# A change to a kernel

A Trainium2 kernel in raw Bass. Each change is traced through the code before it is run; then its result is given, and at the end why.

## The inputs

From the reference program:

~~~python
kernel_name = 'mk_decoder_postln_d2_seqx_r8_7b1a79'
~~~

The reference program's inputs, by name, type and shape:

~~~text
x: float32 [32, 128, 128]
ctx_1024: float32 [32, 77, 128]
fside_Bx16xSxS2_0: float32 [32, 16, 128, 77]
fside_SxS2_0: float32 [128, 77]
mask_BxS2_bf0: bool [32, 77]
L0_attn_wq: float32 [128, 128]
L0_attn_wk: float32 [128, 128]
L0_attn_wv: float32 [128, 128]
L0_attn_wo: float32 [128, 128]
L0_xattn_Wq1: float32 [8, 128, 16]
L0_xattn_Wk1: float32 [8, 128, 16]
L0_xattn_Wv1: float32 [8, 128, 16]
L0_xattn_Wo1: float32 [128, 128]
L0_xattn_Wq2: float32 [8, 128, 16]
L0_xattn_Wk2: float32 [8, 128, 16]
L0_xattn_Wv2: float32 [8, 128, 16]
L0_xattn_Wo2: float32 [128, 128]
L0_xattn_E1: float32 [64, 128]
L0_xattn_D1: float32 [128, 64]
L0_xattn_E2: float32 [64, 128]
L0_xattn_D2: float32 [128, 64]
L0_xattn_g1: float32 [128]
L0_xattn_b1: float32 [128]
L0_xattn_g2: float32 [128]
L0_xattn_b2: float32 [128]
L0_xattn_g3: float32 [128]
L0_xattn_b3: float32 [128]
L0_ffn_router_w: float32 [8, 128]
L0_ffn_router_bias: float32 [8]
L0_ffn_sw1: float32 [128, 256]
L0_ffn_sw3: float32 [128, 256]
L0_ffn_sw2: float32 [256, 128]
L0_ffn_ew1: float32 [8, 128, 128]
L0_ffn_ew2: float32 [8, 128, 128]
L1_attn_ln_w: float32 [128]
L1_attn_ln_b: float32 [128]
L1_attn_W_in: float32 [128, 512]
L1_attn_conv_w: float32 [256, 1, 4]
L1_attn_conv_b: float32 [256]
L1_attn_W_xproj: float32 [256, 40]
L1_attn_W_dt: float32 [8, 256]
L1_attn_b_dt: float32 [256]
L1_attn_A_log: float32 [256, 16]
L1_attn_D_param: float32 [256]
L1_attn_W_out: float32 [256, 128]
L1_xattn_Wq: float32 [128, 128]
L1_xattn_bq: float32 [128]
L1_xattn_Wk: float32 [128, 128]
L1_xattn_bk: float32 [128]
L1_xattn_Wv: float32 [128, 128]
L1_xattn_bv: float32 [128]
L1_xattn_Wo: float32 [128, 128]
L1_xattn_bo: float32 [128]
L1_ffn_gate_W: float32 [8, 128]
L1_ffn_W_gate: float32 [8, 512, 128]
L1_ffn_W_up: float32 [8, 512, 128]
L1_ffn_W_down: float32 [8, 128, 512]
~~~

## The kernel

This version passes the check below. Parts that the changes do not touch are left out, as marked.

~~~python
from contextlib import ExitStack
import concourse.bass as bass
import numpy as np
from concourse import mybir
F32 = mybir.dt.float32
BF16 = mybir.dt.bfloat16
ALU = mybir.AluOpType
ACT = mybir.ActivationFunctionType
AX_X = mybir.AxisListType.X
P = 128
B = 32
D = 128
GB = 4
NG = B // GB
T = GB * P
# ... lines 16 to 22 left out
    def sb(self, name, shape, dt=F32, ctx=None):
        return (ctx or self.ctx).enter_context(self.nc.sbuf_tensor(name, shape, dt))
# ... lines 25 to 63 left out
LN_SEMS = "st mv lv rs"
def pipeline(eng, slot, shift, n, setup, early, prepare, step, end):
    def body(g, par, left):
        for i in range(shift, n):
            step(g, par, i, left)
            for name, stage in prepare.items():
                if left and slot[name] == i:
                    stage(g + 1, 1 - par)
            for name, stage in early.items():
                if left == 2 and slot[name] == i:
                    stage(g + 2, par)
        for i in range(shift):
            if left:
                step(g + 1, 1 - par, i, left)
# ... lines 78 to 91 left out
def attention(c, tag, cross, W, wsem, wcount, xsem=None, loads=None):
    nc, X, PS = c.nc, c.X, c.PS
# ... lines 94 to 99 left out
    s = c.sems(tag, "xs xTp xT kp rot q k bd vp v z s_ready mx ma d e sm rr ex rTp ptp pt o_ready oT yp yr y2 xw cs cTp cT am rc amg " + LN_SEMS)
    ctx = ExitStack()
    sb = lambda n, sh, dt=F32: c.sb(tag + n, sh, dt, ctx)
    Xs = sb("Xs", [P, GB, D])
    xT = sb("xT", [D, T])
    QM = sb("QM", [D, 2, 4, T] if cross else [D, 2, T])
# ... lines 106 to 108 left out
    R = sb("R", [D, 4, T])
# ... lines 110 to 116 left out
    rT = sb("rT", [D, T])
    one = sb("one", [P, 1])
    oT = sb("oT", [D, T])
    Y = sb("Y", [P, GB, D])
    if cross:
        bqm = sb("bqm", [D, 4])
        XB = sb("XB", [P, GB, D])
        Cs = sb("Cs", [S2, GB, D])
        cT = sb("cT", [D, GB, S2])
        am8 = sb("am8", [P, S2])
        padr = sb("padr", [P, B, S2])
# ... lines 128 to 130 left out
    def bank(i, rows=P, n=512):
        return PS[0:rows, i, 0:n]
# ... lines 133 to 143 left out
    with nc.Block() as block:
        @block.sync
        def _(sp):
            if loads is not None:
                loads(sp)
            if cross:
                sp.dma_start(Cs[:, :, :], c.dram["ctx"][:, 0:GB, :]).then_inc(s["cs"], 16)
                with sp.Fori(1, NG) as g:
                    sp.wait_ge(s["cTp"], g)
                    sp.dma_start(Cs[:, :, :], c.dram["ctx"][:, bass.ds(g * GB, GB), :]).then_inc(s["cs"], 16)
        @block.gpsimd
        def _(pool):
# ... lines 156 to 188 left out
            def body(g, par, left):
                if left:
                    if left == 2:
# ... lines 192 to 194 left out
                if cross:
                    nc.gpsimd.tensor_tensor(XB[:, :, :], group(c, g), W["bo"][:, :].rearrange("p (o d) -> p o d", o=1).to_broadcast([P, GB, D]), ALU.add).then_inc(s["y2"], 1)
# ... lines 197 to 202 left out
        def _(act):
# ... lines 204 to 206 left out
            def x_transposed(g):
                act.wait_ge(s["xTp"], g + 1)
                nc.scalar.copy(xT[:, :], bank(AUX)).then_inc(s["xT"], 1)
            def values(g, par):
                act.wait_ge(s["vp"], g + 1)
                nc.scalar.copy(V[:, par].rearrange("p m (j c) -> p m j c", c=32 + DH)[:, :, :, 0:DH], bank(AUX).rearrange("p (m j d) -> p m j d", j=HG, d=DH)).then_inc(s["v"], 1)
            def context(g):
                act.wait_ge(s["cTp"], g + 1)
                nc.scalar.copy(flat(cT[:, :, :]), bank(AUX, D, GB * S2)).then_inc(s["cT"], 1)
# ... lines 216 to 227 left out
            def slot(g, u, left):
                act.wait_ge(s["ptp"], g * UN + u + 1)
                act.wait_ge(s["o_ready"], g * UN + (u if u else 0))
                nc.scalar.copy(PT[:, u % 2], PS[0:KL, 4:6, :].rearrange("p i (h q) -> p (i h) q", q=P)).then_inc(s["pt"], 1)
                if u + 1 < UN or left:
                    act.wait_ge(s["sm"], g * UN + u)
                    exps(g + (u + 1) // UN, (u + 1) % UN)
            def prelude():
# ... lines 236 to 248 left out
                nc.scalar.copy(PT[:, 0], PS[0:KL, 4:6, :].rearrange("p i (h q) -> p (i h) q", q=P)).then_inc(s["pt"], 1)
                exps(0, 1)
                x_transposed(1)
            def body(g, par, left):
                for u in range(1, UN):
                    slot(g, u, left)
                    if left:
# ... lines 256 to 262 left out
                        elif u == 6:
                            values(g + 1, 1 - par)
                act.wait_ge(s["rTp"], g + 1)
                nc.scalar.copy(rT[:, :], bank(AUX)).then_inc(s["rc"], 1)
                if left:
                    slot(g + 1, 0, left)
                if left == 2:
# ... lines 270 to 272 left out
        def _(dve):
            def less_max(g, par, u):
# ... lines 275 to 280 left out
                if not (isinstance(g, int) and g == 0 and u < 2):
# ... lines 282 to 328 left out
            def body(g, par, left):
                for u in range(2, UN):
# ... lines 331 to 333 left out
                    else:
# ... lines 335 to 337 left out
                        if left:
                            less_max(g + 1, 1 - par, 0)
                    if left:
# ... lines 341 to 343 left out
                        elif u <= 4:
# ... lines 345 to 348 left out
                if left:
# ... lines 350 to 352 left out
                dve.wait_ge(s["yp"], g + 1)
                if cross:
                    dve.wait_ge(s["y2"], g + 1)
# ... lines 356 to 358 left out
                if left:
                    less_max(g + 1, 1 - par, 2)
                    sums(g + 1, 1)
                    if left == 2 and not cross:
# ... lines 363 to 366 left out
        def _(pe):
# ... lines 368 to 372 left out
            def transpose_context(g):
                pe.wait_ge(s["cs"], g * 16 + 16)
                pe.wait_ge(s["xT"], g + 1)
                for b in range(GB):
                    ins = nc.tensor.transpose(PS[0:D, AUX, b * S2:(b + 1) * S2], Cs[:, b, :], c.identf[0:S2, 0:S2])
# ... lines 378 to 401 left out
            def score(g, par, u):
# ... lines 403 to 406 left out
                if not (isinstance(g, int) and g == 0 and u < 2):
# ... lines 408 to 446 left out
            def body(g, par, left):
                for u in range(1, UN):
# ... lines 449 to 452 left out
                    elif left:
                        score(g + 1, 1 - par, u + 2 - UN)
                    if left:
# ... lines 456 to 462 left out
                        elif u <= 4:
                            project(g + 1, u - 1)
                        elif u == 5:
                            project_values(g + 1)
                    if u == UN - 1:
                        pe.wait_ge(s["ex"], g + 1)
                        if left:
# ... lines 470 to 474 left out
                if left:
# ... lines 476 to 481 left out
                ins.then_inc(s["yp"], 1)
                if left:
                    outputs(g + 1, 1 - par, 0)
                if left == 2:
# ... lines 486 to 490 left out
def linear_attention_block(c, W, wsem, wcount, out):
    nc, X, PS = c.nc, c.X, c.PS
# ... lines 493 to 496 left out
    LANES = 2
    NI = NG // LANES
# ... lines 499 to 503 left out
    class Lane:
        def __init__(self, i):
            sb = lambda n, sh, dt=F32: c.sb(f"x{i}_" + n, sh, dt, ctx)
            self.i = i
            self.s = c.sems(f"x{i}_", "ys cs cTp cT yTp yT q kv vs mx d e sm rc pk pq a bda sTp sT bm tt o y2 n b "
                            "d1 hs d2 x " + LN_SEMS)
            self.Y = sb("Y", [P, GB, D])
            self.Y2 = sb("Y2", [P, GB, D])
            self.YT = sb("YT", [D, T])
            self.Cs = sb("Cs", [S2, GB, D])
# ... lines 514 to 520 left out
            self.sT = sb("sT", [D, T])
            self.TT = sb("TT", [P, 2, GB * 4, W16])
            self.hs = sb("hs", [HID, T])
            self.ln = {k: (v if k in ("half", "eps") else sb("ln_" + k, v.shape)) for k, v in c.ln.items()}
        def bank(self, k, r=P):
            return PS[0:r, 4 * self.i + k, :]
# ... lines 527 to 531 left out
    def run(eng, setup, stages):
        setup()
        with eng.Fori(0, NI) as g:
# ... lines 535 to 537 left out
    with nc.Block() as block:
        @block.sync
        def _(sp):
            for L in lanes:
                sp.dma_start(L.Cs[:, :, :], c.dram["ctx"][:, L.i * GB:(L.i + 1) * GB, :]).then_inc(L.s["cs"], 16)
            with sp.Fori(1, NI) as g:
                for L in lanes:
                    sp.wait_ge(L.s["cTp"], g)
                    sp.dma_start(L.Cs[:, :, :], c.dram["ctx"][:, bass.ds((g * LANES + L.i) * GB, GB), :]).then_inc(L.s["cs"], 16)
        @block.gpsimd
        def _(pool):
# ... lines 549 to 561 left out
            def rows(L, g):
                pool.wait_ge(L.s["y2"], g * 4 + 4)
# ... lines 564 to 566 left out
            with pool.Fori(0, NI - 1) as g:
# ... lines 568 to 570 left out
            for stage in stages + [rstd(4)]:
                for L in lanes:
                    stage(L, NI - 1)
        @block.scalar
        def _(act):
            def setup():
                act.wait_ge(wsem, wcount)
                act.wait_ge(wp, 2)
                nc.scalar.copy(M[:, :, :], PS[:, 0, 0:2 * D].rearrange("p (i d) -> p i d", i=2)).then_inc(ws, 1)
            def context(L, g):
                act.wait_ge(L.s["cTp"], g + 1)
                nc.scalar.copy(flat(L.cT[:, :, :]), L.bank(2)[:, 0:GB * S2]).then_inc(L.s["cT"], 1)
            def y_transposed(k):
                def stage(L, g):
                    act.wait_ge(L.s["yTp"], g * 3 + k)
                    if k < 3:
                        nc.scalar.copy(L.YT[:, :].rearrange("p (b w a) -> p b w a", b=GB, w=W8), L.bank(3).rearrange("p (b a w) -> p b w a", b=GB, w=W8)).then_inc(L.s["yT"], 1)
                    else:
                        nc.scalar.copy(L.YT[:, :], L.bank(3)).then_inc(L.s["yT"], 1)
                return stage
            def values(k):
                def stage(L, g):
                    act.wait_ge(L.s["kv"], g * 2 + k)
                    nc.scalar.copy(flat(L.V[0:KL[k], :, :]), L.bank(2, KL[k])).then_inc(L.s["vs"], 1)
# ... lines 595 to 601 left out
            def softmax_transposed(k):
                def stage(L, g):
                    act.wait_ge(L.s["sTp"], g * 2 + k)
                    nc.scalar.copy(L.sT[:, :], L.bank(3)).then_inc(L.s["sT"], 1)
# ... lines 606 to 612 left out
        def _(dve):
# ... lines 614 to 646 left out
            def residual(k, done, bk):
                def stage(L, g):
                    dve.wait_ge(L.s[done], g * (1 if k == 3 else 2) + (1 if k == 3 else k))
                    nc.vector.tensor_tensor(flat(L.Y2[:, :, :]), L.bank(bk), flat(L.Y[:, :, :]), ALU.add).then_inc(L.s["y2"], 1)
                    dve.wait_ge(L.s["y2"], g * 4 + k)
# ... lines 652 to 665 left out
            def outer_sum(L, g):
                dve.wait_ge(L.s["b"], g * 3 + 3)
                nc.vector.tensor_tensor(L.Y2[:, :, :], L.Y[:, :, :], group(c, g * LANES + L.i), ALU.add).then_inc(L.s["y2"], 1)
                dve.wait_ge(L.s["y2"], g * 4 + 4)
# ... lines 670 to 675 left out
        def _(pe):
# ... lines 677 to 680 left out
            def context(L, g):
                pe.wait_ge(L.s["cs"], g * 16 + 16)
                transposes(L, 2, L.Cs, "cTp", S2)
# ... lines 684 to 779 left out
def routed_ffn(c, W, wsem, wcount, out):
    nc, X, PS = c.nc, c.X, c.PS
# ... lines 782 to 785 left out
    s = c.sems("f_", "xs xTp xT lg h1 h3 ex sg h t y0 acc0 ep ge ey acc x " + LN_SEMS)
    ctx = ExitStack()
    sb = lambda n, sh, dt=F32: c.sb("f_" + n, sh, dt, ctx)
    Xs = sb("Xs", [P, GB, D])
    xT = sb("xT", [D, 2, T])
    sg = sb("sg", [P, SC, T])
    hs = sb("hs", [P, SC, T])
# ... lines 793 to 800 left out
    G = sb("G", [P, 2, T])
    Acc = sb("Acc", [P, 2, GB, D])
    ln = c.ln
    bank = lambda i, r=P: PS[0:r, i, :]
    bc = lambda ap: ap.rearrange("p (n o) -> p n o", o=1).to_broadcast([P, GB, NE])
    SR = TOP2 + 14
    def first(g, e):
        return isinstance(g, int) and g == 0 and e < 2
    with nc.Block() as block:
        @block.gpsimd
        def _(pool):
            def rows(g, par):
                if not isinstance(g, int) or g > 0:
# ... lines 814 to 817 left out
            pipeline(pool, SLOT, SH, NE, lambda: None, {"rows": rows}, {}, lambda g, par, e, left: None, {"rstd": rstd})
        @block.scalar
        def _(act):
            def x_copy(g, par):
                act.wait_ge(s["xTp"], g + 1)
                nc.scalar.copy(xT[:, par, :], bank(0)).then_inc(s["xT"], 1)
# ... lines 824 to 828 left out
            def step(g, par, e, left):
                act.wait_ge(s["ep"], g * NE + e + 1)
                if not first(g, e):
# ... lines 832 to 835 left out
        def _(dve):
# ... lines 837 to 863 left out
                        step(nc.vector.tensor_tensor(t["key"][:, :, :], t["key"][:, :, :], bc(den[:, 3, :]), ALU.mult))
                        step(nc.vector.tensor_tensor(comb[:, par], t["ss"][:, :, :], t["key"][:, :, :], ALU.add))
                        assert k == SR
                return stage
            def product(g, par):
                dve.wait_ge(s["sg"], g + 1)
                dve.wait_ge(s["h3"], g + 1)
                nc.vector.tensor_tensor(hs[:, :, :], PS[:, 0:2, :], sg[:, :, :], ALU.mult).then_inc(s["h"], 1)
            def start(g, par):
                dve.wait_ge(s["y0"], g + 1)
                nc.vector.tensor_tensor(flat(Acc[:, par]), bank(2), flat(group(c, g)), ALU.add).then_inc(s["acc0"], 1)
            def step(g, par, e, left):
                dve.wait_ge(s["ey"], g * NE + e + 1)
                dve.wait_ge(s["acc0"] if e == 0 else s["acc"], g + 1 if e == 0 else g * NE + e)
                for b in range(GB):
                    ins = nc.vector.scalar_tensor_tensor(Acc[:, par, b, :], PS[:, 4 + e % 2, b * D:(b + 1) * D], comb[:, par, b, e:e + 1], Acc[:, par, b, :], ALU.mult, ALU.add)
                ins.then_inc(s["acc"], 1)
            def stats(g, par):
                dve.wait_ge(s["acc"], g * NE + NE)
                ln_stats(dve, nc, Acc[:, par], ln, s, g + 1)
            def norm(g, par):
                ln_apply(dve, nc, group(c, g), Acc[:, par], ln, s, g + 1, s["x"])
            pipeline(dve, SLOT, SH, NE, lambda: dve.wait_ge(wsem, wcount), {},
                     {"product": product, "route1": route(1), "route2": route(2), "route3": route(3), "route4": route(4), "start": start}, step,
                     {"stats": stats, "norm": norm})
        @block.tensor
        def _(pe):
            def transpose(g, par):
                pe.wait_ge(s["xs"], g + 1)
                if not isinstance(g, int) or g > 0:
                    pe.wait_ge(s["h"], g)
                for b in range(GB):
                    ins = nc.tensor.transpose(PS[:, 0, b * P:(b + 1) * P], Xs[:, b, :], c.identf[:, :])
                ins.then_inc(s["xTp"], 1)
            def gate(g, par):
                pe.wait_ge(s["xT"], g + 1)
                for b in range(GB):
                    ins = nc.tensor.matmul(PS[:, 1, b * NE:(b + 1) * NE], xT[:, par, b * P:(b + 1) * P], W["rw"][:, :], start=True, stop=True)
                ins.then_inc(s["lg"], 1)
                if not isinstance(g, int) or g > 0:
                    pe.wait_ge(s["acc0"], g)
                for i in range(SC):
                    ins = nc.tensor.matmul(bank(2 + i), W["sw1"][:, i * P:(i + 1) * P], xT[:, par, :], start=True, stop=True)
                ins.then_inc(s["h1"], 1)
            def other(g, par):
                pe.wait_ge(s["ex"], g + 1)
                for i in range(SC):
                    ins = nc.tensor.matmul(bank(i), W["sw3"][:, i * P:(i + 1) * P], xT[:, par, :], start=True, stop=True)
                ins.then_inc(s["h3"], 1)
            def shared(g, par):
                pe.wait_ge(s["h"], g + 1)
                for b in range(GB):
                    for i in range(SC):
                        ins = nc.tensor.matmul(PS[:, 2, b * D:(b + 1) * D], hs[:, i, b * P:(b + 1) * P], W["sw2"][:, i, :], start=(i == 0), stop=(i == SC - 1))
                ins.then_inc(s["y0"], 1)
            def hidden(g, par, e):
                if not first(g, e):
                    pe.wait_ge(s["ge"], g * NE + e - 1)
                nc.tensor.matmul(bank(6 + e % 2), W["ew1"][:, e, :], xT[:, par, :], start=True, stop=True).then_inc(s["ep"], 1)
            def step(g, par, e, left):
                if isinstance(g, int) and g == 0 and e == 0:
                    hidden(0, 0, 0)
                    hidden(0, 0, 1)
                pe.wait_ge(s["ge"], g * NE + e + 1)
                if not first(g, e):
                    pe.wait_ge(s["acc"], g * NE + e - 1)
                for b in range(GB):
                    ins = nc.tensor.matmul(PS[:, 4 + e % 2, b * D:(b + 1) * D], G[:, e % 2, b * P:(b + 1) * P], W["ew2"][:, e, :], start=True, stop=True)
                ins.then_inc(s["ey"], 1)
                if e + 2 < NE:
                    hidden(g, par, e + 2)
                elif left:
                    hidden(g + 1, 1 - par, e + 2 - NE)
            pipeline(pe, SLOT, SH, NE, lambda: pe.wait_ge(wsem, wcount), {"x_T": transpose}, {"gate": gate, "other": other, "shared": shared}, step, {})
    c.end_phase(ctx)
PHASES[3] = routed_ffn
def state_space(c, W, wsem, wcount, out):
    nc, X, PS = c.nc, c.X, c.PS
    CH, NS, DC = 2, 16, 4
    NI = NS * CH
# ... lines 944 to 950 stand in the diff
    Xn = sb("Xn", [P, GB, D])
    xnT = sb("xnT", [D, GB, DC - 1 + P])
    Wc = sb("Wc", [D, DC, CH * P])
    U2 = sb("U2", [P, 2, CH, T])
    SZ = sb("SZ", [P, 2, CH, T])
    DT = sb("DT", [P, 2, CH, T])
    DU = sb("DU", [P, 2, CH, T])
    hi = sb("hi", [96, 2, T], BF16)
    E1 = sb("E1", [P, CH, T])
    E2 = sb("E2", [P, CH, T])
    L = sb("L", [P, CH, T])
    YG = sb("YG", [P, CH, T])
    dtr = sb("dtr", [8, T])
# ... lines 964 to 970 stand in the diff
    ln, iln = c.ln, {k: (c.sb("m_i" + k, v.shape, F32, ctx) if k not in ("half", "eps") else v) for k, v in c.ln.items()}
    bank = lambda i, r=P: PS[0:r, i, :]
    bl = lambda ap: ap.rearrange("p (b l) -> p b l", b=GB)
    AUX = (7, 0)
    SLOT = {"gated": 3, "output": 0, "residual": 5, "rstd": 4, "norm": 7, "project_z": 8, "z_copy": 9, "project_x": 10, "silus": 13, "dt_b_c": 14,
            "parts": 19, "rest": 21, "middle": 23, "last": 23, "dt": 21, "dt_bias": 25, "one_more": 28, "logs": 28,
            "rounding": 28, "softplus": 28, "inputs": 28, "inner_stats": 11, "inner_rstd": 12, "inner_norm": 15, "xn_T": 23, "xn_copy": 25}
    def first(g, i, depth):
        return isinstance(g, int) and g == 0 and i < depth
    with nc.Block() as block:
        @block.sync
        def _(sp):
            sp.dma_start(Wc[:, :, :], c.dram["w4_cwr"]).then_inc(s["cw"], 16)
        @block.gpsimd
        def _(pool):
            def setup():
                nc.gpsimd.memset(xnT[:, :, 0:DC - 1], 0.0).then_inc(s["xp0"], 1)
                nc.gpsimd.memset(dA[:, :, :, 0:1], 0.0).then_inc(s["z0"], 1)
                pool.wait_ge(wsem, wcount)
                pool.wait_ge(s["cw"], 16)
                nc.gpsimd.tensor_tensor(Wc[:, :, :], Wc[:, :, :], W["win"][:, 0:CH * P].rearrange("p (o e) -> p o e", o=1).to_broadcast([D, DC, CH * P]), ALU.mult).then_inc(s["wc"], 1)
            def inner_norm(g, par):
                ln_rstd(pool, nc, iln, si, g + 1)
# ... lines 994 to 1006 stand in the diff
        @block.scalar
        def _(act):
            def setup():
                act.wait_ge(wsem, wcount)
                act.wait_ge(s["xp0"], 1)
                act.wait_ge(s["z0"], 1)
                nc.scalar.activation(A[:, :, :], W["alog"][:, :, :], ACT.Exp).then_inc(s["A"], 1)
                act.wait_ge(s["A"], 1)
                nc.scalar.activation(A[:, :, :], A[:, :, :], ACT.Copy, scale=-1.0).then_inc(s["A"], 1)
                act.wait_ge(s["A"], 2)
            def normalised(g, par):
                act.wait_ge(s["xnp"], g + 1)
                nc.scalar.activation(xnT[:, :, DC - 1:DC - 1 + P], bl(bank(0)), ACT.Identity, scale=W["lnw"][:, 0:1], bias=W["lnb"][:, 0:1]).then_inc(s["xnT"], 1)
            def z_copied(g, par):
                for ch in range(CH):
                    act.wait_ge(s["z"], g * CH + ch + 1)
                    nc.scalar.copy(SZ[:, par, ch, :], bank(AUX[ch])).then_inc(s["zc"], 1)
            def silus(g, par):
                for ch in range(CH):
                    act.wait_ge(s["xpc"], g * CH + ch + 1)
                    nc.scalar.activation(U2[:, par, ch, :], bank(AUX[ch]), ACT.Silu, bias=W["cb"][:, ch:ch + 1]).then_inc(s["u"], 1)
                act.wait_ge(s["zc"], g * CH + CH)
                nc.scalar.activation(SZ[:, par], SZ[:, par], ACT.Silu).then_inc(s["sz"], 1)
                nc.scalar.preload_act_table_set("natural_log_exp_and_others")
            def parts(g, par):
                act.wait_ge(s["dtp"], g + 1)
                nc.scalar.copy(dtr[:, :], bank(7, 8)).then_inc(s["dtr"], 1)
                act.wait_ge(s["bcp"], g + 1)
                nc.scalar.copy(hi[:, par, :], bank(0, 96)).then_inc(s["hi"], 1)
            def step_sizes(g, par):
                for ch in range(CH):
                    act.wait_ge(s["dv"], g * CH + ch + 1)
                    nc.scalar.activation(DT[:, par, ch, :], bank(AUX[ch]), ACT.Identity, bias=W["bdt"][:, ch:ch + 1]).then_inc(s["ab"], 1)
                act.wait_ge(s["ab"], g * 3 + 2)
                nc.scalar.activation(L[:, :, :], DT[:, par], ACT.Abs).then_inc(s["ab"], 1)
                act.wait_ge(s["ab"], g * 3 + 3)
                nc.scalar.activation(E1[:, :, :], L[:, :, :], ACT.Exp, scale=-1.0).then_inc(s["e"], 1)
            def logs(g, par):
                act.wait_ge(s["w"], g + 1)
                nc.scalar.activation(L[:, :, :], E2[:, :, :], ACT.Ln).then_inc(s["l"], 1)
            def step(g, par, i, left):
                n, ch = i // CH, i % CH
                if i == 0:
                    act.wait_ge(s["dt"], g + 1)
                if not first(g, i, ND):
                    act.wait_ge(s["h"], g * NI + i - ND + 1)
                nc.scalar.activation(dA[:, i % ND, :, 1:P], bl(DT[:, par, ch, :])[:, :, 1:P], ACT.Exp, scale=A[:, ch, n:n + 1]).then_inc(s["dA"], 1)
                if ch == 0:
                    act.wait_ge(s["C"], g * NS + n + 1)
# ... lines 1056 to 1061 stand in the diff
            def setup():
                dve.wait_ge(wsem, wcount)
                dve.wait_ge(s["xp0"], 1)
                dve.wait_ge(s["z0"], 1)
            def stats(g, par):
                ln_stats(dve, nc, group(c, g), iln, si, g + 1)
            def normalise(g, par):
                ln_apply_fused(dve, nc, Xn, group(c, g), iln, si, g + 1, s["n"])
            def rest(g, par):
                dve.wait_ge(s["hi"], g + 1)
                nc.vector.tensor_tensor(R[:, :], bank(0, 96), hi[:, par, :], ALU.subtract).then_inc(s["r"], 1)
            def middle(g, par):
                dve.wait_ge(s["r"], g * 2 + 1)
                nc.vector.tensor_copy(hi[32:64, par, :], R[32:64, :]).then_inc(s["sp"], 1)
                nc.vector.tensor_copy(hi[64:96, par, :], R[64:96, :]).then_inc(s["sp"], 1)
            def last(g, par):
                dve.wait_ge(s["sp"], g * 3 + 2)
                nc.vector.tensor_tensor(R[64:96, :], R[64:96, :], hi[64:96, par, :], ALU.subtract).then_inc(s["r"], 1)
                dve.wait_ge(s["r"], g * 2 + 2)
                nc.vector.tensor_copy(hi[64:96, par, :], R[64:96, :]).then_inc(s["sp"], 1)
            def one_more(g, par):
                dve.wait_ge(s["e"], g + 1)
                nc.vector.tensor_scalar(E2[:, :, :], E1[:, :, :], 1.0, None, ALU.add).then_inc(s["w"], 1)
            def rounding(g, par):
                dve.wait_ge(s["w"], g + 1)
                nc.vector.scalar_tensor_tensor(E1[:, :, :], E2[:, :, :], -1.0, E1[:, :, :], ALU.add, ALU.subtract).then_inc(s["t"], 1)
            def softplus(g, par):
                dve.wait_ge(s["l"], g + 1)
                nc.vector.scalar_tensor_tensor(DT[:, par], DT[:, par], 0.0, L[:, :, :], ALU.max, ALU.add).then_inc(s["m"], 1)
                dve.wait_ge(s["m"], g + 1)
                dve.wait_ge(s["t"], g + 1)
                nc.vector.tensor_tensor(DT[:, par], DT[:, par], E1[:, :, :], ALU.subtract).then_inc(s["dt"], 1)
            def step(g, par, i, left):
# ... lines 1095 to 1109 stand in the diff
                    nc.vector.scalar_tensor_tensor(YG[:, ch, :], U2[:, par, ch, :], W["dp"][:, ch:ch + 1], bank(5 + ch), ALU.mult, ALU.add).then_inc(s["y1"], 1)
                dve.wait_ge(s["y1"], g * 2 + 2)
                nc.vector.tensor_tensor(YG[:, :, :], YG[:, :, :], SZ[:, par], ALU.mult).then_inc(s["y2"], 1)
            def residual(g, par):
                dve.wait_ge(s["yp"], g + 1)
                nc.vector.scalar_tensor_tensor(flat(Xn[:, :, :]), flat(group(c, g)), 2.0, bank(7), ALU.mult, ALU.add).then_inc(s["r2"], 1)
                dve.wait_ge(s["r2"], g + 1)
                ln_stats(dve, nc, Xn, ln, s, g + 1)
            def norm(g, par):
                ln_apply_fused(dve, nc, group(c, g), Xn, ln, s, g + 1, s["x"])
            pipeline(dve, SLOT, SH, NI, setup, {"inner_stats": stats, "inner_norm": normalise},
                     {"rest": rest, "middle": middle, "last": last, "one_more": one_more, "rounding": rounding, "softplus": softplus}, step,
                     {"gated": gated, "residual": residual, "norm": norm})
        @block.tensor
        def _(pe):
            def setup():
                pe.wait_ge(wsem, wcount)
                pe.wait_ge(s["wc"], 1)
            def transposed(g, par):
                pe.wait_ge(s["n"], g + 1)
                if not isinstance(g, int) or g > 0:
                    pe.wait_ge(s["ab"], g * 3)
                for b in range(GB):
                    ins = nc.tensor.transpose(PS[:, 0, b * P:(b + 1) * P], Xn[:, b, :], c.identf[:, :])
                ins.then_inc(s["xnp"], 1)
            def project_z(g, par):
                pe.wait_ge(s["xnT"], g + 1)
                for ch in range(CH):
                    nc.tensor.matmul(bank(AUX[ch]), W["win"][:, (CH + ch) * P:(CH + ch + 1) * P], xnT[:, :, DC - 1:DC - 1 + P], start=True, stop=True).then_inc(s["z"], 1)
            def project_x(g, par):
                for ch in range(CH):
                    pe.wait_ge(s["zc"], g * CH + ch + 1)
                    for k in range(DC):
                        ins = nc.tensor.matmul(bank(AUX[ch]), Wc[:, k, ch * P:(ch + 1) * P], xnT[:, :, k:k + P], start=(k == 0), stop=(k == DC - 1))
                    ins.then_inc(s["xpc"], 1)
            def dt_b_c(g, par):
                pe.wait_ge(s["u"], g * CH + CH)
                for ch in range(CH):
                    ins = nc.tensor.matmul(bank(7, 8), W["wxd"][:, ch, :], U2[:, par, ch, :], start=(ch == 0), stop=(ch == CH - 1))
                ins.then_inc(s["dtp"], 1)
                for ch in range(CH):
                    ins = nc.tensor.matmul(bank(0, 96), W["wxb"][:, ch, :], U2[:, par, ch, :], start=(ch == 0), stop=(ch == CH - 1))
                ins.then_inc(s["bcp"], 1)
            def step_sizes(g, par):
                pe.wait_ge(s["dtr"], g + 1)
                for ch in range(CH):
                    if ch == 1:
                        pe.wait_ge(s["r"], g * 2 + 1)
                    nc.tensor.matmul(bank(AUX[ch]), W["wdt"][:, ch * P:(ch + 1) * P], dtr[:, :], start=True, stop=True).then_inc(s["dv"], 1)
            def spread(g, par, n):
# ... lines 1160 to 1166 stand in the diff
            def step(g, par, i, left):
                n, ch = i // CH, i % CH
                if isinstance(g, int) and g == 0 and i == 0:
                    spread(0, 0, 0)
                    spread(0, 0, 1)
                if n == 0 and not (isinstance(g, int) and g == 0):
                    pe.wait_ge(s["y1"], g * 2 - 1 + ch)
                pe.wait_ge(s["hC"], g * NI + i + 1)
                nc.tensor.matmul(bank(5 + ch), c.identf[:, :], hC[:, i % ND, :], start=(n == 0), stop=(n == NS - 1)).then_inc(s["yacc"], 1)
                if ch == 0:
                    if n + 2 < NS:
                        spread(g, par, n + 2)
                    elif left:
                        spread(g + 1, 1 - par, n + 2 - NS)
            def output(g, par):
                pe.wait_ge(s["y2"], g + 1)
                for b in range(GB):
                    for ch in range(CH):
                        ins = nc.tensor.matmul(PS[:, 7, b * D:(b + 1) * D], YG[:, ch, b * P:(b + 1) * P], W["wout"][:, ch, :], start=(ch == 0), stop=(ch == CH - 1))
                ins.then_inc(s["yp"], 1)
            pipeline(pe, SLOT, SH, NI, setup, {"xn_T": transposed}, {"project_z": project_z, "project_x": project_x, "dt_b_c": dt_b_c, "dt": step_sizes}, step,
                     {"output": output})
    c.end_phase(ctx)
PHASES[4] = state_space
def context_attention(c, W, wsem, wcount, out):
    attention(c, "k_", True, W, wsem, wcount)
PHASES[5] = context_attention
def sinkhorn_ffn(c, W, wsem, wcount, out):
    nc, X, PS = c.nc, c.X, c.PS
    NE, F, ITERS, SK_EPS = 8, 512, 20, 0.05
    FC = F // P
    K2 = 2 * B
    NT = (2 * B * P + NE * (P - 1)) // P
    RB = 4
    ROUND = 12582912.0
    HALF = 127.0 / 256.0
    TRP, LOG, SINK = (0, 1), (2, 3), 6
    RANK, TOTAL, IDS = 0, 1, 2
    GATE, UP, HTB, XTB, YB = (0, 1), (2, 3), (4, 5), 6, 7
    ctx = ExitStack()
    sb = lambda n, sh, dt=F32: c.sb("e_" + n, sh, dt, ctx)
    s = c.sems("e_", "xd xTp xL lg la rm rd re rs rl ra cm cT gm dg gM cd ce cs ct cl ca t w mb rk v tt "
                     "os ot rr id te wl we xT xTc gu sg h hT hTc y yc a2 x st mv lv rs2 out")
    gs = list(c.sems("e_", " ".join(f"g{i}" for i in range(RB))).values())
    ys = list(c.sems("e_", " ".join(f"y{i}" for i in range(RB))).values())
    yl = list(c.sems("e_", " ".join(f"l{i}" for i in range(RB))).values())
    sl = {"st": s["st"], "mv": s["mv"], "lv": s["lv"], "rs": s["rs2"]}
    XD, YD = c.XD, c.YD
    XL = sb("XL", [P, 2, T])
    LA = sb("LA", [P, B, NE])
    E = sb("E", [P, B, NE])
    rm, rs, rl = sb("rm", [P, B]), sb("rs", [P, B]), sb("rl", [P, B])
    cm, cs, cl = sb("cm", [P, NE]), sb("cs", [P, NE]), sb("cl", [P, NE])
    gm, dg = sb("gm", [NE, 1]), sb("dg", [NE, NE])
    t = {"m": rm, "idx": W["idx"]}
    for n, (sh, dt) in late_weights().items():
        W[n] = sb("w_" + n, sh, dt)
    for n in ("key", "sel2", "oh1", "oh2"):
        t[n] = sb(n, [P, B, NE])
    Mb = sb("Mb", [P, B, NE], BF16)
    cnt, inc, exc = sb("cnt", [P, NE, B]), sb("inc", [P, NE, B]), sb("exc", [P, NE, B])
    tiles, tinc, tst = sb("tiles", [P, NE]), sb("tinc", [P, NE]), sb("tst", [P, NE])
    offs, pos = sb("offs", [P, B, NE]), sb("pos", [P, B, NE])
    pk, tq, sq = sb("pk", [P, K2]), sb("tq", [P, K2]), sb("sq", [P, K2])
    OS = sb("OS", [P, K2, P], BF16)
    OT = sb("OT", [P, K2, NT], BF16)
    RT = sb("RT", [P, K2, 2, NT], BF16)
    zz, vv, bv = sb("zz", [P, NT]), sb("vv", [P, NT]), sb("bv", [P, NT])
    ids = sb("ids", [P, NT], mybir.dt.int32)
    ge = sb("ge", [P, NT, NE - 1])
    tef = sb("tef", [P, NT])
    te = sb("te", [P, NT], mybir.dt.int32)
    XG = sb("XG", [P, RB, D])
    xT = sb("xT", [D, 2, P])
    Sg = sb("Sg", [P, 2, F])
    H = sb("H", [P, 2, F])
    HT = sb("HT", [P, 2, F])
    Yo = sb("Yo", [P, RB, D])
    Y1 = sb("Y1", [P, RB, 2, GB, D])
    Acc = sb("Acc", [P, 2, GB, D])
    ln = c.ln
    bank = lambda i, r=P: PS[0:r, i, :]
    rows = lambda ap: ap.rearrange("p (b o) -> p b o", o=1).to_broadcast([P, B, NE])
    cols = lambda ap: ap.rearrange("p (o e) -> p o e", o=1).to_broadcast([P, B, NE])
# ... lines 1251 to 1253 left out
    with nc.Block() as block:
        @block.sync
        def _(sp):
            for k in (0, 1):
                sp.dma_start(XD[P * (RB + k * B):P * (RB + k * B + B), :].rearrange("(b p) d -> p b d", p=P), X[:, :, :]).then_inc(s["xd"], 16)
# ... lines 1259 to 1264 left out
            def expert_rows(g):
                if g >= RB:
                    sp.wait_ge(s["a2"], 2 * (g - RB) + 2)
                for k in (0, 1):
                    r0 = P * (RB + k * B + g * GB)
# ... lines 1270 to 1300 left out
        def _(act):
            act.wait_ge(wsem, wcount)
            for g in range(NG):
# ... lines 1304 to 1306 left out
                nc.scalar.copy(XL[:, g % 2], bank(TRP[g % 2])).then_inc(s["xL"], 1)
# ... lines 1308 to 1324 left out
            def turned(i):
# ... lines 1326 to 1328 left out
                nc.scalar.copy(HT[:, i % 2, :], bank(HTB[i % 2])).then_inc(s["hTc"], 1)
# ... lines 1330 to 1335 left out
        def _(dve):
# ... lines 1337 to 1379 left out
            step(nc.vector.tensor_copy(cnt[:, :, :], PS[:, TOTAL, 0:B * NE].rearrange("p (b e) -> p e b", e=NE)))
            step(nc.vector.tensor_tensor_scan(flat3(inc[:, :, :]), W["again"][:, :], flat3(cnt[:, :, :]), 0.0, ALU.mult, ALU.add))
            step(nc.vector.tensor_tensor(exc[:, :, :], inc[:, :, :], cnt[:, :, :], ALU.subtract))
            step(nc.vector.tensor_scalar(tiles[:, :], inc[:, :, B - 1], 1.0 / P, HALF, ALU.mult, ALU.add))
# ... lines 1384 to 1387 left out
            step(nc.vector.tensor_tensor(pos[:, :, :], PS[:, RANK, 0:B * NE].rearrange("p (b e) -> p b e", e=NE), offs[:, :, :], ALU.add))
            for k, oh in enumerate((t["oh1"], t["oh2"])):
                step(nc.vector.tensor_tensor(oh[:, :, :], oh[:, :, :], pos[:, :, :], ALU.mult))
                step(nc.vector.tensor_reduce(pk[:, k * B:(k + 1) * B], oh[:, :, :], AX_X, ALU.add))
# ... lines 1392 to 1447 left out
        def _(pe):
# ... lines 1449 to 1477 left out
            nc.tensor.matmul(PS[:, RANK, 0:B * NE], W["tri"][:, :], counts, start=True, stop=True)
            nc.tensor.matmul(PS[:, TOTAL, 0:B * NE], W["onesb"][:, :], counts, start=True, stop=True).then_inc(s["rk"], 1)
# ... lines 1480 to 1526 left out
def plan_weights():
    return {
# ... lines 1529 to 1536 left out
        5: {"wq": [D, D], "wk": [D, D], "wv": [D, D], "wo": [D, D], "bq": [D, 1], "bk": [D, 1], "bv": [P, D], "bo": [P, D],
            "hmask": [D, 4], "gmask": [D, 4], "amask": [P, S2], "pad": ([P, B, S2], mybir.dt.uint8)},
# ... lines 1539 to 1543 left out
def program(nc, dram, out):
    ctx = ExitStack()
    with ctx:
        c = Core(nc, ctx, dram)
        c.X = c.sb("X", [P, B, D])
# ... lines 1549 to 1552 left out
        c.PS = ctx.enter_context(nc.psum_tensor("PS", [P, 8, 512], F32))
        rows = P * (2 * B + 4)
# ... lines 1555 to 1557 left out
        for ph, ws in plan.items():
            Ws[ph] = {}
            for n, sh in ws.items():
                sh, dt = sh if isinstance(sh, tuple) else (sh, F32)
# ... lines 1562 to 1571 left out
        def later_loads(sp):
            sp.dma_start(c.X[:, GB:B, :], dram["x"][:, GB:B, :]).then_inc(s_rest, 16)
# ... lines 1574 to 1597 left out
def layout(a):
# ... lines 1599 to 1606 left out
    w["w1_wq"], w["w1_wk"], w["w1_wv"], w["w1_wo"] = (a["L0_attn_" + n].T for n in ("wq", "wk", "wv", "wo"))
    w["w1_wqp"], w["w1_wkp"] = a["L0_attn_wq"].T[:, swap], a["L0_attn_wk"].T[:, swap]
# ... lines 1609 to 1611 left out
    w["w1_cos"] = np.cos(ang)[:, i].T.astype(f)
    w["w1_sin"] = (np.sin(ang)[:, i].T * np.where(np.arange(D) % 2, 1, -1)[:, None]).astype(f)
# ... lines 1614 to 1618 left out
    for k in (1, 2):
        w[f"w2_wq{k}"] = head(a[f"L0_xattn_Wq{k}"])
        w[f"w2_wkv{k}"] = np.stack([head(a[f"L0_xattn_Wk{k}"]), head(a[f"L0_xattn_Wv{k}"])], 1)
        wo = a[f"L0_xattn_Wo{k}"].T.reshape(4, 2, 16, D)
# ... lines 1623 to 1628 left out
    w["w2_d1"], w["w2_d2"] = a["L0_xattn_D1"].T, a["L0_xattn_D2"].T
# ... lines 1630 to 1634 left out
    w["w3_rw"] = a["L0_ffn_router_w"].T
# ... lines 1636 to 1640 left out
    ch = lambda m: m.reshape(2, P, -1).transpose(1, 0, 2)
    w["w4_lnw"], w["w4_lnb"] = a["L1_attn_ln_w"][:, None], a["L1_attn_ln_b"][:, None]
    w["w4_win"], w["w4_wdt"] = a["L1_attn_W_in"], a["L1_attn_W_dt"]
    w["w4_cwr"] = np.tile(a["L1_attn_conv_w"][:, 0, :].T[None], (D, 1, 1))
    w["w4_cb"], w["w4_bdt"], w["w4_dp"] = (ch(a["L1_attn_" + n])[:, :, 0] for n in ("conv_b", "b_dt", "D_param"))
    w["w4_alog"], w["w4_wout"] = ch(a["L1_attn_A_log"]), ch(a["L1_attn_W_out"])
    wx = ch(a["L1_attn_W_xproj"])
    w["w4_wxd"], w["w4_wxb"] = wx[:, :, 0:8], np.tile(wx[:, :, 8:40], (1, 1, 3))
    w["w4_sel"] = (np.arange(96)[:, None] % 32 == np.arange(32)[None, :]).astype(bf)
    for n in ("q", "k", "v", "o"):
        w["w5_w" + n] = a["L1_xattn_W" + n].T
# ... lines 1652 to 1654 left out
    w["w5_pad"] = np.broadcast_to(a["mask_BxS2_bf0"][None], (P, B, S2))
    w["w6_gw"], w["w6_idx"], w["w6_ones"] = a["L1_ffn_gate_W"].T, w["w3_idx"], np.ones((P, P), f)
# ... lines 1657 to 1661 left out
    w["w6_again"] = np.tile((np.arange(256) % B != 0).astype(f), (P, 1))
    return w
def kernel(**inputs):
# ... lines 1665 to 1675 left out
    out = nc.dram_tensor("out_0_dram", (B, P, D), F32, kind="ExternalOutput").ap()
# ... lines 1677 to 1679 left out
~~~

## The check

Each version is built for the chip and then run in the instruction-level simulator with its race detector on. The run must end, and the outputs must be finite and agree with the reference within bounds. A version can fail by a data race, a semaphore race, a deadlock, NaN or inf, wrong values, a read of memory that it has not written, or a refusal by the build. The simulator fills memory that was never written with NaN and refuses most reads of bytes that still belong to an earlier tile.

## Change 1, to the kernel above

~~~diff
--- before.py
+++ after.py
@@ -944,7 +944,7 @@
     ND = 4
     SH = 8
     s = c.sems("m_", "A cw wc xp0 z0 n xnp xnT xpc z zc sz u dtp dtr bcp hi r sp dv ab e w l t m dt du "
-                     "B C dA dBu h Cs hC yacc y1 y2 yp r2 x " + LN_SEMS + " ist imv ilv irs")
+                     "B C dA dBu0 dBu1 h Cs Bs hC yacc y1 y2 yp r2 x " + LN_SEMS + " ist imv ilv irs")
     si = {k: s["i" + k] for k in LN_SEMS.split()}
     ctx = ExitStack()
     sb = lambda n, sh, dt=F32: c.sb("m_" + n, sh, dt, ctx)
@@ -964,7 +964,8 @@
     R = sb("R", [96, T])
     A = sb("A", [P, CH, NS])
     dA = sb("dA", [P, ND, GB, P])
-    dBu = sb("dBu", [P, 2, T])
+    dBu = sb("dBu", [P, CH, 2, T])
+    Bs = sb("Bs", [P, 2, T])
     hst = sb("h", [P, ND, T])
     Cs = sb("Cs", [P, ND, T])
     hC = sb("hC", [P, ND, T])
@@ -994,13 +995,26 @@
             def inputs(g, par):
                 pool.wait_ge(s["dt"], g + 1)
                 nc.gpsimd.tensor_tensor(DU[:, par], DT[:, par], U2[:, par], ALU.mult).then_inc(s["du"], 1)
+            def other_input(g, par, n):
+                pool.wait_ge(s["du"], g + 1)
+                pool.wait_ge(s["Bs"], g * NS + n + 1)
+                if not first(g, n, 2):
+                    pool.wait_ge(s["h"], g * NI + CH * (n - 1))
+                nc.gpsimd.tensor_tensor(dBu[:, 1, n % 2, :], Bs[:, n % 2, :], DU[:, par, 1, :], ALU.mult).then_inc(s["dBu1"], 1)
             def step(g, par, i, left):
                 n = i // CH
+                if isinstance(g, int) and g == 0 and i == 0:
+                    other_input(0, 0, 0)
                 pool.wait_ge(s["h"], g * NI + i + 1)
                 pool.wait_ge(s["Cs"], g * NS + n + 1)
                 if not first(g, i, ND):
                     pool.wait_ge(s["yacc"], g * NI + i - ND + 1)
                 nc.gpsimd.tensor_tensor(hC[:, i % ND, :], hst[:, i % ND, :], Cs[:, n % ND, :], ALU.mult).then_inc(s["hC"], 1)
+                if i % CH == 0:
+                    if n + 1 < NS:
+                        other_input(g, par, n + 1)
+                    elif left:
+                        other_input(g + 1, 1 - par, 0)
             def norm(g, par):
                 ln_rstd(pool, nc, ln, s, g + 1)
             pipeline(pool, SLOT, SH, NI, setup, {"inner_rstd": inner_norm}, {"inputs": inputs}, step, {"rstd": norm})
@@ -1056,6 +1070,10 @@
                     if not first(g, n, ND):
                         act.wait_ge(s["hC"], g * NI + CH * (n - ND + 1))
                     nc.scalar.copy(Cs[:, n % ND, :], bank(3 + n % 2)).then_inc(s["Cs"], 1)
+                    act.wait_ge(s["B"], g * NS + n + 1)
+                    if not first(g, n, 2):
+                        act.wait_ge(s["dBu1"], g * NS + n - 1)
+                    nc.scalar.copy(Bs[:, n % 2, :], bank(1 + n % 2)).then_inc(s["Bs"], 1)
             pipeline(act, SLOT, SH, NI, setup, {"xn_copy": normalised}, {"z_copy": z_copied, "silus": silus, "parts": parts, "dt_bias": step_sizes, "logs": logs}, step, {})
         @block.vector
         def _(dve):
@@ -1095,15 +1113,18 @@
                 n, ch = i // CH, i % CH
                 if i == 0:
                     dve.wait_ge(s["du"], g + 1)
-                dve.wait_ge(s["B"], g * NS + n + 1)
-                if not first(g, i, 2):
-                    dve.wait_ge(s["h"], g * NI + i - 1)
-                nc.vector.tensor_tensor(dBu[:, i % 2, :], bank(1 + n % 2), DU[:, par, ch, :], ALU.mult).then_inc(s["dBu"], 1)
-                dve.wait_ge(s["dBu"], g * NI + i + 1)
+                if ch == 0:
+                    dve.wait_ge(s["B"], g * NS + n + 1)
+                    if not first(g, n, 2):
+                        dve.wait_ge(s["h"], g * NI + CH * (n - 2) + 1)
+                    nc.vector.tensor_tensor(dBu[:, 0, n % 2, :], bank(1 + n % 2), DU[:, par, 0, :], ALU.mult).then_inc(s["dBu0"], 1)
+                    dve.wait_ge(s["dBu0"], g * NS + n + 1)
+                else:
+                    dve.wait_ge(s["dBu1"], g * NS + n + 1)
                 dve.wait_ge(s["dA"], g * NI + i + 1)
                 if not first(g, i, ND):
                     dve.wait_ge(s["hC"], g * NI + i - ND + 1)
-                nc.vector.tensor_tensor_scan(hst[:, i % ND, :], dA[:, i % ND].rearrange("p b l -> p (b l)"), dBu[:, i % 2, :], 0.0, ALU.mult, ALU.add).then_inc(s["h"], 1)
+                nc.vector.tensor_tensor_scan(hst[:, i % ND, :], dA[:, i % ND].rearrange("p b l -> p (b l)"), dBu[:, ch, n % 2, :], 0.0, ALU.mult, ALU.add).then_inc(s["h"], 1)
             def gated(g, par):
                 dve.wait_ge(s["yacc"], g * NI + NI)
                 for ch in range(CH):
@@ -1160,7 +1181,8 @@
                 if n == 0:
                     pe.wait_ge(s["sp"], g * 3 + 3)
                 if not first(g, n, 2):
-                    pe.wait_ge(s["dBu"], g * NI + 2 * (n - 1))
+                    pe.wait_ge(s["dBu0"], g * NS + n - 1)
+                    pe.wait_ge(s["Bs"], g * NS + n - 1)
                     pe.wait_ge(s["Cs"], g * NS + n - 1)
                 nc.tensor.matmul(bank(1 + n % 2), W["sel"][:, n:n + 1].to_broadcast([96, P]), hi[:, par, :], start=True, stop=True).then_inc(s["B"], 1)
                 nc.tensor.matmul(bank(3 + n % 2), W["sel"][:, NS + n:NS + n + 1].to_broadcast([96, P]), hi[:, par, :], start=True, stop=True).then_inc(s["C"], 1)
~~~

### Trace

1. The hunks in order.
   - Semaphores: `dBu` becomes `dBu0` and `dBu1`; `Bs` is added.
   - Buffers: `dBu` becomes `[P, CH, 2, T]`; `Bs [P, 2, T]` is new.
   - Pool: `other_input` makes channel 1's product from `Bs` and `DU`.
   - Act: `step` copies `bank(1 + n % 2)` into `Bs`.
   - Vector: `step` makes only channel 0's product, and the scan reads `dBu[:, ch, n % 2, :]`.
   - PE: `spread` waits on `dBu0` and `Bs` instead of `dBu`.

2. Space and legality. T = 512, so `dBu` grows from 4096 to 8192 bytes per partition and `Bs` adds 4096, which is 8 KiB more. The printed buffers of this phase come to roughly 106 KiB before `X`, the weights and the norm scratch. The total cannot be formed, because the weight plan is left out. Pool's operands `dBu`, `Bs` and `DU` are all SBUF F32. Act and Vector may both read PSUM. Each scan operand still has 512 elements.

3. Is `dBu[:, 1, n % 2]` safe between Pool and Vector? Product n overwrites the data of n-2, whose scan is i = 2(n-2)+1, at `h` count 2(n-1). The line `pool.wait_ge(s["h"], g * NI + CH * (n - 1))` asks for exactly that. For n = 2, g = 0 it is 2; for n = 15 it is 28; for g = 1, n = 0 it is 30, the scan of n = 14. The scan waits `dBu1 >= g * NS + n + 1`. Both directions are ordered.

4. Is `dBu[:, 0, n % 2]` safe? Its previous reader is scan i = 2(n-2), at count 2(n-2)+1. Vector waits `h >= g * NI + CH * (n - 2) + 1`: 1 for n = 2, and 29 for g = 1, n = 0. The scan waits `dBu0 >= g * NS + n + 1`, so the same-engine read-after-write has its semaphore.

5. Is `Bs` safe? Act rewrites slot n%2 after `dBu1 >= g * NS + n - 1`, which is product n-2 finished. Pool reads after `Bs >= g * NS + n + 1`. For n = 2 the Act wait is 1, and for g = 1, n = 0 it is 15, product 14. These counts are exact.

6. Does PE overwrite bank 1+n%2 too soon? It has two readers of n-2: Vector at `dBu0` count n-1 and Act at `Bs` count n-1. `spread` waits on both. At n = 2 both are 1, and at n = 15 both are 14. No write meets a read.

7. Do the first trips deadlock? Pool calls `other_input(0, 0, 0)`, which needs `du` 1 and `Bs` 1. Act step 0 needs `dt`, `C` 1 and `B` 1; PE gives the last two before its own first `hC` wait. Vector step 0 uses `dBu0` and raises `h` to 1. Pool makes hC 0, then product 1 needs `Bs` 2 from Act step 2, whose `B` 2 comes from PE's second opening spread. Nothing in that chain needs Pool's product 1.

8. A middle trip, slot 28, where DT is finished. Pool step 28 asks for product 15, so it needs Act step 30. Act passes `logs`, which needs Vector's `one_more` after Vector step 28. That step needs `hC` 25 and `dA` 29. Act step 30 needs `h` 27, `hC` 24, `dBu1` 14, and B 15's spread from PE step 26. None needs Pool to leave step 28. Pool then runs `inputs`, whose `dt` comes from Vector's `softplus`. No cycle forms.

9. The group change. Pool step 30 asks for product (g+1, 0). `du` was raised at slot 28, its spread was issued at PE step 28, and Act step (g+1, 0) needs `h` only to g*32+29. Vector's `gated` at slot 3 follows Vector step (g+1, 3), which needs product (g+1, 1). That follows Pool step (g+1, 0) and Act step (g+1, 2), with spread 1 issued at PE step 30. PE step (g+1, 0) waits for `y1` from `gated`, but only spread 2 stands behind it. No cycle here either. In the last group `elif left` stops the lookahead.

10. Is `DU` still protected? Pool writes parity 1-par at slot 28 of g. The reads of group g-1 finished before its scans, and Pool has since waited on later `h` counts. That is ordered.

11. Do Act and Vector meet in one PSUM bank? Vector runs `dve.wait_ge(s["B"], g * NS + n + 1)` and then reads `bank(1 + n % 2)` across all partitions. Act runs `act.wait_ge(s["B"], g * NS + n + 1)` and then `nc.scalar.copy(Bs[:, n % 2, :], bank(1 + n % 2))`, the same bank and quadrants. Could another wait separate them?
    - Act's further waits in this step before Bs n are `dt` at i = 0, `C` to n+1, `h` to at most i-3, `hC` to 2(n-3), and `dBu1` to n-1. None is Vector's product n, `dBu0` n+1.
    - Vector's waits before product n are `du`, `B` and `h` to 2(n-2)+1. None is `Bs` n+1.
    
    At g = 0, n = 0 both engines are released by `B` 1 plus dt/du and can read bank 1 together. At n = 1 the same holds on bank 2. Before the change only Vector read banks 1 and 2, and Act's copy used `bank(3 + n % 2)`.

12. Is such a pair a fault when both only read? The PSUM page of the Trainium skill states that two different engines on one bank × quadrant at once raise `PSUM_COLLISION`. A ScalarE read against a VectorE read is included, and colliding readers mostly return wrong data. The pair is therefore an unordered bank conflict on the chip. Whether the simulator's detector reports read against read is not shown by the printed lines.

13. Weighing. Counts, slot reuse and lookahead all close, and the arithmetic is unchanged: the same B times DU feeds the same scan. The one open fault is the unordered Act and Vector reads of banks 1 and 2, met first at g = 0, n = 0. The forecast is a data race in the form of a PSUM bank conflict, with doubt only over whether the detector counts two reads.

Verdict before the run: it fails with a data race (chance of passing: 45 in 100).

### Result

The version failed with a data race.

~~~text
PsumBankConflict: PSUM bank conflict (core 0): Activation READ(PS) and the earlier DVE READ(PS) both use PSUM bank 1, partitions 0-31, and nothing orders them: the earlier instruction is DVE instruction #1628 and engine Activation is only synchronized with DVE instructions through #1627.
Prior Instruction I-6444 : DVE TensorTensor wait:S[m_B]>=1 out=[dt.float32@m_dBu_set:[[2048, 128], [1, 512]]] in=[dt.float32@PS_set+512:[[4096, 128], [1, 512]], dt.float32@m_DU_set:[[2048, 128], [1, 512]]] op=AluOpType.mult  update:S[m_dBu0]++1
Current Instruction I-5422 : ACT TensorCopy wait:S[m_B]>=1 out=[dt.float32@m_Bs_set:[[1024, 128], [1, 512]]] in=[dt.float32@PS_set+512:[[4096, 128], [1, 512]]]  update:S[m_Bs]++1
~~~

## Trying a fix

Steps 11 and 12 found this fault. Act's copy into `Bs` (I-5422) and Vector's `dBu0` product (I-6444) are both released by `m_B` >= 1 and read bank 1. A repair has to order the copy after that product, in every trip.

~~~diff
--- before.py
+++ after.py
@@ -1072,4 +1072,5 @@
                     nc.scalar.copy(Cs[:, n % ND, :], bank(3 + n % 2)).then_inc(s["Cs"], 1)
                     act.wait_ge(s["B"], g * NS + n + 1)
+                    act.wait_ge(s["dBu0"], g * NS + n + 1)
                     if not first(g, n, 2):
                         act.wait_ge(s["dBu1"], g * NS + n - 1)
~~~

Act now copies bank 1 + n % 2 only after Vector's product n. The reverse direction is held by `spread` n+2, which waits for `Bs` n+1 before it raises the `B` that Vector needs. The new risk is a cycle: Act step 2n needs Vector's product n, which needs scan 2n-1, `dBu1` n and `dA` 2n, all from earlier work. Slots 23 and 28 and the group change close too. Left-out lines leave some doubt. Chance of passing: 88 in 100.

The patched version passed the check.

The pass confirms that the added wait removes the conflict and closes no cycle; no chip ran the patched version. It cures the fault and keeps the whole change. "A repair has to order the copy after that product" is too strong: Vector's product waiting for the copy would separate the two reads as well. Given up is the overlap of the copy with that product, and Pool's channel 1 product now follows Vector's.

## Why change 1 failed

The rule is in the PSUM page of the Trainium skill: two engines may not be on one bank and quadrant at once, even when both only read. A wait that both readers share on the producer does not order them with each other.

In the passing kernel's `state_space` only Vector read banks 1 and 2, and Act's `Cs` copy used `bank(3 + n % 2)`. That page reports wrong data for colliding readers, so overlapping reads would be expected to return wrong values on a chip (not run).

The trace in hindsight. The forecast was right. Step 11 decided it and step 12 supplied the rule. The result settles step 12's doubt: the detector does report read against read.

Step 9 has one false phrase, "only spread 2 stands behind it". The `y1` wait also holds back PE's accumulating matmul with its `yacc` increment, and PE's later steps.

The counts in steps 3 to 6 and 8 recompute as written. Steps 8 and 9 lean on the order inside `pipeline`, part of which is left out. The failing run stopped at the conflict, but the patched version only adds a wait to it and ran to the end, which bears out their finding of no deadlock.

To carry over. When a change gives a second engine a read of a PSUM bank in a quadrant that another engine also reads, check that something orders the two readers with each other; a shared wait on the producer's semaphore can release both at once.
